# A change to a kernel

A Trainium2 kernel in Tile for eight cores. Each change is traced through the code before it is run; then its result is given, and at the end why.

## The inputs

From the reference program:

~~~python
kernel_name = 'mk_seq_postln_d1_jaxref_r8_30e129'
~~~

The reference program's inputs, by name, type and shape, before any split over the cores:

~~~text
L0_attn_x: bfloat16 [16, 512, 128]
L0_attn_w_qkv: bfloat16 [128, 384]
L0_attn_b_qkv: bfloat16 [384]
L0_attn_w_proj: bfloat16 [128, 128]
L0_attn_b_proj: bfloat16 [128]
L0_ffn_attn_nw: bfloat16 [128]
L0_ffn_attn_nb: bfloat16 [128]
L0_ffn_wg: bfloat16 [128, 8]
L0_ffn_inter_w: bfloat16 [8, 128, 512]
L0_ffn_inter_b: bfloat16 [8, 512]
L0_ffn_output_w: bfloat16 [8, 512, 128]
L0_ffn_output_b: bfloat16 [8, 128]
L0_ffn_res_inter_w: bfloat16 [128, 512]
L0_ffn_res_inter_b: bfloat16 [512]
L0_ffn_res_output_w: bfloat16 [512, 128]
L0_ffn_res_output_b: bfloat16 [128]
L0_ffn_res_coef: bfloat16 [128, 2]
~~~

## The kernel

This version passes the check below.

~~~python
import math
from contextlib import ExitStack, nullcontext
import concourse.tile as tile
from concourse import bass, mybir
from concourse.libnrt import (
    PhysicalAddress,
    get_dma_mask_from_physical,
    logical_to_physical_core_id,
)
F32 = mybir.dt.float32
BF = mybir.dt.bfloat16
F16 = mybir.dt.float16
I32 = mybir.dt.int32
ALU = mybir.AluOpType
AF = mybir.ActivationFunctionType
AX = mybir.AxisListType
NE = 8
NB = 15
ND = NB - NE
SL = NB * 64
CAP = 1024
ISQ = 128.0 ** -0.5
GROUP = [list(range(8))]
def input_shard_spec():
    cores = ("core_a", "core_b", "hbm")
    return {"L0_attn_x": (cores, None, None), "L0_ffn_inter_w": (cores, None, None),
            "L0_ffn_inter_b": (cores, None), "L0_ffn_output_w": (cores, None, None)}
def kernel(tc, ins, outs):
    nc = tc.nc
    V, S, G, PE, SP = nc.vector, nc.scalar, nc.gpsimd, nc.tensor, nc.sync
    out = outs[0]
    x = ins["L0_attn_x"]
    pid = nc.vector.partition_id()
    with ExitStack() as es:
        cp = es.enter_context(tc.tile_pool(name="const", bufs=1))
        wp = es.enter_context(tc.tile_pool(name="work", bufs=2))
        pp = es.enter_context(tc.psum_pool(name="ps", bufs=4))
        def ct(shape, dt, name):
            return cp.tile(shape, dt, name=name)
        def wt(shape, dt, name, bufs=None):
            return wp.tile(shape, dt, name=name)
        def ps(b, shape=(128, 512), dt=F32):
            return pp.tile(list(shape), dt, name=f"ps{b}", bufs=2 if b == "x" else 3)
        cnt_mine = ct([16, NE], F32, "cnt_mine")
        cnt_all = ct([16, 8, NE], F32, "cnt_all")
        recv = ct([128, 8, 2, 512], BF, "recv")
        xb = [ct([128, 4, 128], BF, f"xb{b}") for b in range(2)]
        SP.dma_start(out=xb[0][:], in_=x[0].rearrange("(p j) d -> p j d", j=4))
        wqkv = ct([128, 384], BF, "wqkv")
        S.dma_start(out=wqkv[:], in_=ins["L0_attn_w_qkv"][:, :])
        wpj = ct([128, 128], BF, "wpj")
        S.dma_start(out=wpj[:], in_=ins["L0_attn_w_proj"][:, :])
        bcol = ct([128, 3], BF, "bcol")
        SP.dma_start(out=bcol[:], in_=ins["L0_attn_b_qkv"].rearrange("(c p) -> p c", p=128))
        bprow = ct([1, 128], BF, "bprow")
        S.dma_start(out=bprow[:], in_=ins["L0_attn_b_proj"].rearrange("(o d) -> o d", o=1))
        SP.dma_start(out=xb[1][:], in_=x[1].rearrange("(p j) d -> p j d", j=4))
        ncol = ct([128, 2], BF, "ncol")
        SP.dma_start(out=ncol[:, 0:1], in_=ins["L0_ffn_attn_nw"].rearrange("(p o) -> p o", o=1))
        SP.dma_start(out=ncol[:, 1:2], in_=ins["L0_ffn_attn_nb"].rearrange("(p o) -> p o", o=1))
        w1r = ct([128, 512], BF, "w1r")
        SP.dma_start(out=w1r[:], in_=ins["L0_ffn_inter_w"][0])
        b1 = ct([1, 512], BF, "b1")
        SP.dma_start(out=b1[:], in_=ins["L0_ffn_inter_b"][:, :])
        Wm = ct([128, 1024], BF, "Wm")
        S.dma_start(out=Wm[:, 512:1024].rearrange("p (c m) -> p c m", c=4),
                    in_=ins["L0_ffn_output_w"][0].rearrange("(c p) m -> p c m", p=128))
        W = ct([128, NE, 1024], BF, "W")
        Wf = W[:].rearrange("p e i -> p (e i)")
        wgc = ct([128, 10], BF, "wgc")
        SP.dma_start(out=wgc[:, 0:8], in_=ins["L0_ffn_wg"][:, :])
        SP.dma_start(out=wgc[:, 8:10], in_=ins["L0_ffn_res_coef"][:, :])
        rb1 = ct([1, 512], BF, "rb1")
        SP.dma_start(out=rb1[:], in_=ins["L0_ffn_res_inter_b"].rearrange("(o d) -> o d", o=1))
        rw1r = ct([128, 512], BF, "rw1r")
        SP.dma_start(out=rw1r[:], in_=ins["L0_ffn_res_inter_w"][:, :])
        onesbf = ct([128, 128], BF, "onesbf")
        V.memset(onesbf[:], 1.0)
        identbf = ct([128, 128], BF, "identbf")
        G.affine_select(out=identbf[:], in_=onesbf[:], pattern=[[1, 128]], compare_op=ALU.is_equal,
                        fill=0.0, base=0, channel_multiplier=-1)
        ident32 = ct([128, 128], F32, "ident32")
        V.tensor_copy(ident32[:], identbf[:])
        ident16 = ct([128, 128], F16, "ident16")
        V.tensor_copy(ident16[:], identbf[:])
        ones32 = ct([16, 128], F32, "ones32")
        V.memset(ones32[:], 1.0 / 16.0)
        epsc = ct([128, 3], F32, "epsc")
        V.memset(epsc[:, 0:1], 1e-5)
        V.memset(epsc[:, 1:2], 1e-17)
        V.memset(epsc[:, 2:3], -math.log(2.0))
        avg32 = ct([128, 128], F32, "avg32")
        V.memset(avg32[:], 1.0 / 128.0)
        m64 = ct([128, NE], F32, "m64")
        V.memset(m64[:], -64.0)
        erank = ct([128, NE], F32, "erank")
        G.iota(erank[:], pattern=[[-1, NE]], base=NE, channel_multiplier=0, allow_small_or_imprecise_dtypes=True)
        lstrict = ct([128, 128], BF, "lstrict")
        G.affine_select(out=lstrict[:], in_=onesbf[:], pattern=[[1, 128]], compare_op=ALU.is_gt,
                        fill=0.0, base=0, channel_multiplier=-1)
        lincl = ct([128, 128], BF, "lincl")
        G.affine_select(out=lincl[:], in_=onesbf[:], pattern=[[1, 128]], compare_op=ALU.is_ge,
                        fill=0.0, base=0, channel_multiplier=-1)
        def late_setup():
            G.dma_start(out=rw2[:], in_=ins["L0_ffn_res_output_w"].rearrange("(c p) m -> p c m", p=128))
            G.iota(e64[:], pattern=[[64, NE]], base=0, channel_multiplier=0, allow_small_or_imprecise_dtypes=True)
            G.iota(kend[:], pattern=[[64, ND], [-64, NE]], base=448 - 64, channel_multiplier=0,
                   allow_small_or_imprecise_dtypes=True)
            G.iota(pidx[:], pattern=[[0, 1]], base=0, channel_multiplier=1, allow_small_or_imprecise_dtypes=True)
            G.iota(iota_s[:], pattern=[[1, SL]], base=0, channel_multiplier=0, allow_small_or_imprecise_dtypes=True)
            G.iota(sidx[:], pattern=[[128, 8]], base=0, channel_multiplier=1, allow_small_or_imprecise_dtypes=True)
            G.dma_start(out=rb2[0:1, :], in_=ins["L0_ffn_res_output_b"].rearrange("(o d) -> o d", o=1))
            G.dma_start(out=b2[0:8, :], in_=ins["L0_ffn_output_b"][:, :])
            G.memset(mhalf[:], -0.5)
            G.memset(phalf[:], 0.5)
            G.memset(rtab[:, 0:8], 1.0)
            G.memset(rtab[:, 8:16], 0.0)
        rw1 = ct([128, 512], BF, "rw1")
        rw2 = ct([128, 4, 128], BF, "rw2")
        rb2 = ct([128, 128], BF, "rb2")
        b2 = ct([128, 128], BF, "b2")
        for t in (rb2, b2):
            V.memset(t[:], 0.0)
        iota_s = ct([128, SL], F16, "iota_s")
        sidx = ct([128, 8], F32, "sidx")
        kend = ct([128, ND, NE], F32, "kend")
        e64 = ct([128, NE], F32, "e64")
        pidx = ct([128, 1], F32, "pidx")
        mhalf = ct([128, 8], F32, "mhalf")
        phalf = ct([128, 8], F32, "phalf")
        rtab = ct([16, 16], F32, "rtab")
        ncf = ct([128, 2], F32, "ncf")
        nw, nb = ncf[:, 0:1], ncf[:, 1:2]
        dcol = ct([128, 1], F32, "dcol")
        fa = ct([128, 128], BF, "fa")
        avgbf = ct([1, 128], BF, "avgbf")
        V.memset(avgbf[:], 1.0 / 128)
        mv_all = ct([128, 2, 4, 2], F32, "mv_all")
        L_all = ct([128, 2, 4, 10], F32, "L_all")
        m8_all = ct([128, 2, 4], F32, "m8_all")
        wgf = ct([128, 10], F32, "wgf")
        wgn = ct([128, 10], F32, "wgn")
        lb = ct([128, 10], F32, "lb")
        S.preload_act_table_set("natural_log_exp_and_others")
        wT = ct([128, 3, 128], BF, "wT")
        p0 = ps("x", (128, 3, 128), BF)
        for i in range(3):
            PE.transpose(p0[:, i], wqkv[:, i * 128:(i + 1) * 128], identbf[:])
        V.tensor_copy(wT[:], p0[:])
        p1 = ps("x", (128, 512))
        PE.matmul(p1[:, 0:128], lhsT=wT[:, 0], rhs=wT[:, 1], start=True, stop=True)
        PE.matmul(p1[:, 128:256], lhsT=wT[:, 2], rhs=wpj[:], start=True, stop=True)
        mq16 = ct([128, 128], F16, "mq16")
        wvp16 = ct([128, 128], F16, "wvp16")
        cb = ct([128, 1], F32, "cb")
        cvb = ct([128, 128], F32, "cvb")
        V.tensor_copy(mq16[:], p1[:, 0:128])
        S.copy(wvp16[:], p1[:, 128:256])
        p2 = ps("x", (128, 512))
        PE.matmul(p2[:, 256:257], lhsT=wT[:, 1], rhs=bcol[:, 0:1], start=True, stop=True)
        V.tensor_copy(cb[:], p2[:, 256:257])
        PE.matmul(p2[:, 384:512], lhsT=bcol[:, 2:3].to_broadcast([128, 128]), rhs=wpj[:], start=True, stop=False)
        PE.matmul(p2[:, 384:512], lhsT=onesbf[0:1, :], rhs=bprow[:], start=False, stop=True)
        V.tensor_copy(cvb[:], p2[:, 384:512])
        state = [dict(), dict()]
        def attention(b):
            st = state[b]
            xT = wt([128, 512], F16, "xT")
            pt = ps(b, (128, 512), BF)
            for j in range(4):
                PE.transpose(pt[:, j * 128:(j + 1) * 128], xb[b][:, j], identbf[:])
            V.tensor_copy(xT[:], pt[:])
            g16 = wt([128, 512], F16, "g16")
            pg = ps(b)
            PE.matmul(pg[:], lhsT=mq16[:], rhs=xT[:], start=True, stop=True)
            S.activation(g16[:], pg[:], AF.Identity, bias=cb[:])
            xcv = wt([128, 4, 128], F32, "xcv")
            G.tensor_tensor(xcv[:], xb[b][:], cvb[:].unsqueeze(1).to_broadcast([128, 4, 128]), op=ALU.add)
            nmax = wt([128, 4], BF, "nmax")
            for q in range(4):
                pq = ps(b)
                with tc.issue_after(state[0]["last_pq"].ins) if b else nullcontext():
                    st["last_pq"] = PE.matmul(pq[:], lhsT=g16[:, q * 128:(q + 1) * 128], rhs=xT[:], start=True, stop=True)
                with tc.issue_after(state[0]["last_max"].ins) if b else nullcontext():
                    st["last_max"] = V.tensor_reduce(nmax[:, q:q + 1], pq[:], axis=AX.X, op=ALU.max, negate=True)
            v16 = wt([128, 4, 129], F16, "v16")
            V.memset(v16[:, :, 128:129], 1.0)
            pv = ps(b, (128, 4, 128))
            for k in range(4):
                PE.matmul(pv[:, k], lhsT=xT[:, k * 128:(k + 1) * 128], rhs=wvp16[:], start=True, stop=True)
            S.copy(v16[:, :, 0:128], pv[:])
            pT = wt([128, 4, 512], F16, "pT")
            for k in range(4):
                pk = ps(b)
                PE.matmul(pk[:], lhsT=xT[:, k * 128:(k + 1) * 128], rhs=g16[:], start=True, stop=False)
                for q in range(4):
                    st["last_pk"] = PE.matmul(pk[:, q * 128:(q + 1) * 128], lhsT=nmax[:, q:q + 1].to_broadcast([128, 128]),
                              rhs=identbf[:], start=False, stop=(q == 3))
                st["last_exp"] = S.activation(pT[:, k], pk[:], AF.Exp, scale=ISQ)
            y = wt([128, 4, 128], F32, "y")
            rs = wt([128, 4], F32, "rs")
            bst = wt([128, 4, 6], F32, "bst")
            mv = mv_all[:, b]
            for h in range(2):
                pa = ps(b, (128, 2, 256))
                for i in range(2):
                    j = 2 * h + i
                    for k in range(4):
                        PE.matmul(pa[:, i, 0:129], lhsT=pT[:, k, j * 128:(j + 1) * 128], rhs=v16[:, k],
                                  start=(k == 0), stop=(k == 3))
                V.reciprocal(rs[:, 2 * h:2 * h + 2], pa[:, :, 128])
                for i in range(2):
                    j = 2 * h + i
                    V.scalar_tensor_tensor(y[:, j], pa[:, i, 0:128], rs[:, j:j + 1], xcv[:, j],
                                           op0=ALU.mult, op1=ALU.add)
                    V.bn_stats(bst[:, j], y[:, j])
                    V.bn_aggr(mv[:, j], bst[:, j])
            st.update(y=y, mv=mv)
        def logits(b):
            st = state[b]
            y, mv = st["y"], st["mv"]
            lv = wt([128, 4], F32, "lv")
            rr = wt([128, 4], F32, "rr")
            if b == 0:
                S.activation(lv[:], mv[:, :, 1], AF.Ln, bias=epsc[:, 1:2])
                st["rr_exp"] = S.activation(rr[:], lv[:], AF.Exp, scale=-0.5)
            else:
                G.tensor_scalar(lv[:], mv[:, :, 1], 1e-17, None, op0=ALU.add)
                G.tensor_tensor(rr[:], lv[:], mhalf[:, 0:4], op=ALU.pow)
            py = ps(b, (128, 4, 128))
            yT = wt([128, 512], F32, "yT")
            for h in range(2):
                for j in (2 * h, 2 * h + 1):
                    PE.transpose(py[:, j], y[:, j], ident32[:])
                S.copy(yT[:, h * 256:(h + 1) * 256], py[:, 2 * h:2 * h + 2].rearrange("p j t -> p (j t)"))
            pl = ps(b, (128, 4, 10))
            for j in range(4):
                PE.matmul(pl[:, j], lhsT=yT[:, j * 128:(j + 1) * 128], rhs=wgn[:], start=True, stop=True)
            nm1 = wt([128, 4], F32, "nm1")
            G.tensor_tensor(nm1[:], mv[:, :, 0], rr[:], op=ALU.mult)
            G.tensor_scalar(nm1[:], nm1[:], -1.0, 1.0, op0=ALU.mult, op1=ALU.add)
            z16 = wt([128, 4, 128], BF, "z16")
            for j in (0, 1):
                S.activation(z16[:, j], y[:, j], AF.Identity, bias=nm1[:, j:j + 1], scale=rr[:, j:j + 1])
            for j in (2, 3):
                G.tensor_scalar(z16[:, j], y[:, j], rr[:, j:j + 1], nm1[:, j:j + 1], op0=ALU.mult, op1=ALU.add)
            st.update(z16=z16, rr=rr, pl=pl)
        def transpose_z(b):
            st = state[b]
            pz = ps(b, (128, 512), BF)
            for j in range(4):
                PE.transpose(pz[:, j * 128:(j + 1) * 128], st["z16"][:, j], identbf[:])
            aT16 = wt([128, 512], BF, "aT16")
            S.copy(aT16[:], pz[:])
            st["aT16"] = aT16
        def fold_n():
            V.tensor_copy(ncf[:], ncol[:])
            V.tensor_tensor(dcol[:], nb, nw, op=ALU.subtract)
            V.tensor_scalar(dcol[:], dcol[:], 1.0 / 128, None, op0=ALU.mult)
            V.tensor_scalar(fa[:], identbf[:], nw, dcol[:], op0=ALU.mult, op1=ALU.add)
        def fold_g():
            G.tensor_scalar(wgf[:], wgc[:], nw, None, op0=ALU.mult)
            pw = ps("x", (128, 2, 10))
            with tc.issue_after(state[0]["last_pk"].ins):
                PE.matmul(pw[:, 0], lhsT=avg32[:], rhs=wgf[:], start=True, stop=True)
                PE.matmul(pw[:, 1], lhsT=ncol[:, 1:2].to_broadcast([128, 128]), rhs=wgc[:], start=True, stop=True)
            with tc.issue_after(state[0]["last_max"].ins):
                V.tensor_tensor(wgn[:], wgf[:], pw[:, 0], op=ALU.subtract)
                V.tensor_copy(lb[:], pw[:, 1])
        def fold_w(dst, w, b):
            pf = ps("x")
            PE.matmul(pf[:], lhsT=fa[:], rhs=w, start=True, stop=False)
            PE.matmul(pf[:], lhsT=avgbf[:], rhs=b, start=False, stop=True)
            S.copy(dst, pf[:])
        def routing(b):
            st = state[b]
            L = L_all[:, b]
            with tc.issue_after(state[0]["last_P"].ins) if b else nullcontext():
                V.tensor_tensor(L, st["pl"][:], st["rr"][:].unsqueeze(2).to_broadcast([128, 4, 10]), op=ALU.mult)
                V.tensor_tensor(L, L, lb[:].unsqueeze(1).to_broadcast([128, 4, 10]), op=ALU.add)
            L8 = L[:, :, 0:8]
            m8 = m8_all[:, b]
            V.tensor_reduce(m8, L8, axis=AX.X, op=ALU.max)
            m8b = m8.unsqueeze(2).to_broadcast([128, 4, 8])
            er = erank[:].unsqueeze(1).to_broadcast([128, 4, 8])
            t1 = wt([128, 4, 8], F32, "t1")
            V.tensor_tensor(t1[:], L8, m8b, op=ALU.is_equal)
            V.tensor_tensor(t1[:], t1[:], er, op=ALU.mult)
            ix = wt([128, 4], F32, "ix")
            V.tensor_reduce(ix[:], t1[:], axis=AX.X, op=ALU.max)
            mask = wt([128, 4, 8], BF, "mask")
            V.tensor_tensor(mask[:], er, ix[:].unsqueeze(2).to_broadcast([128, 4, 8]), op=ALU.is_equal)
            pc = ps(b, (128, 5, 8))
            for ji in range(4):
                PE.matmul(pc[:, 4], lhsT=onesbf[:], rhs=mask[:, ji], start=(ji == 0), stop=(ji == 3))
            for jo in range(4):
                for ji in range(4):
                    PE.matmul(pc[:, jo], lhsT=(lincl if ji < jo else lstrict)[:], rhs=mask[:, ji],
                              start=(ji == 0), stop=(ji == 3))
            loc = pc[:, 0:4]
            em = wt([128, 4], F32, "em")
            V.tensor_scalar(em[:], ix[:], -64.0, 512.0, op0=ALU.mult, op1=ALU.add)
            pad = wt([128, NE], I32, "pad")
            V.tensor_scalar(pad[:], pc[:, 4], -1.0, 63.0, op0=ALU.add, op1=ALU.max)
            V.tensor_scalar(pad[:], pad[:], -64, None, op0=ALU.bitwise_and)
            dd = wt([128, NE + 1], F32, "dd")
            V.memset(dd[:, 0:1], 448.0)
            V.tensor_tensor_scan(dd[:, 1:NE + 1], m64[:], pad[:], 448.0, op0=ALU.add, op1=ALU.add)
            bc = lambda t: t.unsqueeze(1).to_broadcast([128, 4, 8])
            t3 = wt([128, 4, 8], F32, "t3")
            V.tensor_tensor(t3[:], mask[:], loc, op=ALU.mult)
            rank = wt([128, 4], F32, "rank")
            V.tensor_reduce(rank[:], t3[:], axis=AX.X, op=ALU.add)
            t2 = wt([128, 4, 8], F32, "t2")
            V.tensor_tensor(t2[:], mask[:], bc(dd[:, 0:NE]), op=ALU.mult)
            dm = wt([128, 4], F32, "dm")
            V.tensor_reduce(dm[:], t2[:], axis=AX.X, op=ALU.add)
            V.tensor_tensor(em[:], em[:], rank[:], op=ALU.add)
            pos = wt([128, 4], F32, "pos")
            V.scalar_tensor_tensor(pos[:], rank[:], 64.0, dm[:], op0=ALU.is_ge, op1=ALU.mult)
            V.tensor_tensor(pos[:], pos[:], em[:], op=ALU.add)
            pos16 = wt([128, 4], F16, "pos16")
            V.tensor_copy(pos16[:], pos[:])
            cmp = wt([128, ND, NE], F32, "cmp")
            V.tensor_tensor(cmp[:], kend[:], dd[:, 1:NE + 1].unsqueeze(1).to_broadcast([128, ND, NE]), op=ALU.is_ge)
            ebs = wt([128, ND], F32, "ebs")
            V.tensor_reduce(ebs[:], cmp[:], axis=AX.X, op=ALU.add)
            ebi = wt([1, 8], I32, "ebi")
            V.tensor_scalar(ebi[:, 0:ND], ebs[0:1, :], 7.0, None, op0=ALU.min)
            wov = wt([128, ND, 1024], BF, "wov")
            for k in range(ND):
                reg = SP.value_load(ebi[0:1, k:k + 1], min_val=0, max_val=7)
                SP.dma_start(out=wov[:, k], in_=Wf[:, bass.ds(reg * 1024, 1024)])
            P = wt([128, 4, SL], BF, "P")
            for j in range(4):
                st["last_P"] = V.tensor_scalar(P[:, j], iota_s[:], pos[:, j:j + 1], None, op0=ALU.is_equal)
            pb = ps(b)
            for j in range(4):
                PE.matmul(pb[:, j * 128:(j + 1) * 128], lhsT=pos16[:, j:j + 1].to_broadcast([128, 128]),
                          rhs=ident16[:], start=True, stop=True)
            posb = wt([128, 512], F16, "posb")
            S.copy(posb[:], pb[:])
            e1 = wt([128, NB], BF, "e1")
            G.tensor_copy(e1[:, 0:8], identbf[:, 0:8])
            G.tensor_scalar(e1[:, 8:NB], ebs[:], 7.0, pidx[:], op0=ALU.min, op1=ALU.is_equal)
            cnt = wt([128, NE], F32, "cnt")
            S.copy(cnt[:], pc[:, 4])
            st.update(mask=mask, cnt=cnt, rank=rank, wov=wov, e1=e1, P=P, posb=posb)
        def gate():
            L = L_all[:].rearrange("p b j e -> p (b j) e")
            mv = mv_all[:].rearrange("p b j t -> p (b j) t")
            m8 = m8_all[:].rearrange("p b j -> p (b j)")
            lv = ct([128, 8], F32, "lv8")
            sd = ct([128, 8], F32, "sd")
            G.tensor_scalar(lv[:], mv[:, :, 1], 0.25, 0.25e-5, op0=ALU.mult, op1=ALU.add)
            G.tensor_tensor(sd[:], lv[:], phalf[:], op=ALU.pow)
            ef = ct([128, 8], F32, "ef")
            G.tensor_scalar(ef[:], mv[:, :, 1], 1e-5 / 4, 1e-10 / 4, op0=ALU.mult, op1=ALU.add)
            sub = ct([128, 8, 10], F32, "sub")
            G.tensor_tensor(sub[:, :, 0:8], L[:, :, 0:8], m8.unsqueeze(2).to_broadcast([128, 8, 8]), op=ALU.subtract)
            m2 = ct([128, 8], F32, "m2")
            den = ct([128, 8, 10], F32, "den")
            gs = ct([128, 2, 8], F32, "gs")
            with tc.issue_after(state[1]["last_P"].ins):
                V.tensor_tensor(m2[:], L[:, :, 8], L[:, :, 9], op=ALU.max)
                V.tensor_tensor(sub[:, :, 8:10], L[:, :, 8:10], m2[:].unsqueeze(2).to_broadcast([128, 8, 2]),
                                op=ALU.subtract)
                with tc.issue_after(state[1]["gelu_set"].ins):
                    S.activation(sub[:], sub[:], AF.Tanh, scale=0.5)
                V.tensor_scalar(den[:], sub[:], -1.0, 1.0, op0=ALU.mult, op1=ALU.add)
                V.reciprocal(den[:], den[:])
                V.scalar_tensor_tensor(sub[:], sub[:], 1.0, den[:], op0=ALU.add, op1=ALU.mult)
                V.tensor_reduce(gs[:, 0], sub[:, :, 0:8], axis=AX.X, op=ALU.add)
                V.tensor_reduce(gs[:, 1], sub[:, :, 8:10], axis=AX.X, op=ALU.add)
                V.reciprocal(gs[:], gs[:])
            g1 = ct([128, 2, 8], F32, "g1")
            G.tensor_tensor(g1[:], gs[:], sd[:].unsqueeze(1).to_broadcast([128, 2, 8]), op=ALU.mult)
            c0 = ct([128, 8], F32, "c0")
            G.tensor_tensor(c0[:], sub[:, :, 8], g1[:, 1], op=ALU.mult)
            c1 = ct([128, 8], F32, "c1")
            G.tensor_tensor(c1[:], sub[:, :, 9], g1[:, 1], op=ALU.mult)
            G.tensor_tensor(c1[:], c1[:], gs[:, 0], op=ALU.mult)
            for b in range(2):
                state[b].update(c0=c0[:, 4 * b:4 * b + 4], c1=c1[:, 4 * b:4 * b + 4], ef=ef[:, 4 * b:4 * b + 4])
        def build_c(b):
            st = state[b]
            C = wt([128, 8, 512], BF, "C")
            for s in range(8):
                eng = G if s in (3, 7) else V
                with tc.issue_after(state[1]["last_P"].ins) if eng is V else nullcontext():
                    eng.tensor_scalar(C[:, s], st["posb"][:], sidx[:, s:s + 1], None, op0=ALU.is_equal)
            st["C"] = C
        def resmlp_in(b):
            st = state[b]
            hr = wt([128, 4, 512], BF, "hr")
            for c in range(4):
                ph = ps("x")
                PE.matmul(ph[:], lhsT=rw1[:, c * 128:(c + 1) * 128], rhs=st["aT16"][:], start=True, stop=True)
                with tc.issue_after(state[1]["gelu_set"].ins):
                    S.activation(hr[:, c], ph[:], AF.Gelu_apprx_tanh)
            st["hr"] = hr
        def resmlp_out(b):
            st = state[b]
            hr = st["hr"]
            pr = ps("x", (128, 4, 128))
            for j in range(4):
                PE.matmul(pr[:, j], lhsT=onesbf[:], rhs=rb2[:], start=True, stop=False)
                for c in range(4):
                    PE.matmul(pr[:, j], lhsT=hr[:, c, j * 128:(j + 1) * 128], rhs=rw2[:, c], start=False, stop=(c == 3))
            t = wt([128, 4, 128], F32, "tmix")
            for j in range(4):
                V.scalar_tensor_tensor(t[:, j], pr[:, j], st["c0"][:, j:j + 1], st["y"][:, j], op0=ALU.mult, op1=ALU.add)
            st["t"] = t
        def experts(b):
            st = state[b]
            P, e1, wov = st["P"], st["e1"], st["wov"]
            xdT = wt([128, SL], BF, "xdT")
            for lo, hi in ((0, 512), (512, SL)):
                px = ps(b)
                for j in range(4):
                    PE.matmul(px[:, 0:hi - lo], lhsT=st["z16"][:, j], rhs=P[:, j, lo:hi], start=(j == 0), stop=(j == 3))
                if lo == 0:
                    S.copy(xdT[:, lo:hi], px[:, 0:hi - lo])
                elif b == 0:
                    S.copy(xdT[:, lo:hi], px[:, 0:hi - lo])
                else:
                    V.tensor_copy(xdT[:, lo:hi], px[:, 0:hi - lo])
            eo = [wt([128, 4, 128], BF, f"eo{g}") for g in range(2)]
            for g, (k0, k1) in enumerate(((0, NE), (NE, NB))):
                n = k1 - k0
                wsrc = W if g == 0 else wov
                eb = e1[:, k0:k1].unsqueeze(2).to_broadcast([128, n, 64])
                hT = wt([128, 4, 512], BF, "hT")
                for c in range(4):
                    ph = ps(b)
                    for i in range(n):
                        PE.matmul(ph[:, i * 64:(i + 1) * 64], lhsT=wsrc[:, i, c * 128:(c + 1) * 128],
                                  rhs=xdT[:, (k0 + i) * 64:(k0 + i + 1) * 64], start=True, stop=True)
                    with tc.issue_after(state[1]["gelu_set"].ins):
                        st["last_gelu"] = S.activation(hT[:, c, 0:n * 64], ph[:, 0:n * 64], AF.Gelu_apprx_tanh)
                po = ps(b)
                PE.matmul(po[:, 0:n * 64].rearrange("p (k s) -> p k s", s=64), lhsT=b2[:], rhs=eb, start=True, stop=False)
                for i in range(n):
                    for c in range(4):
                        PE.matmul(po[:, i * 64:(i + 1) * 64], lhsT=wsrc[:, i, 512 + c * 128:640 + c * 128],
                                  rhs=hT[:, c, i * 64:(i + 1) * 64], start=False, stop=(i == n - 1 and c == 3))
                eoT = wt([128, 512], BF, "eoT")
                if g == 0:
                    V.tensor_copy(eoT[:, 0:n * 64], po[:, 0:n * 64])
                else:
                    S.copy(eoT[:, 0:n * 64], po[:, 0:n * 64])
                pe = ps(b, (128, 4, 128), BF)
                for s in range(4):
                    w_ = min(128, n * 64 - s * 128)
                    PE.transpose(pe[0:w_, s], eoT[:, s * 128:s * 128 + w_], identbf[:])
                if g == 0:
                    V.tensor_copy(eo[0][:], pe[:])
                else:
                    V.tensor_copy(eo[1][:, 0:3], pe[:, 0:3])
                    V.tensor_copy(eo[1][0:64, 3], pe[0:64, 3])
            st["eo"] = eo
        def combine(b, off):
            st = state[b]
            mask, C, eo = st["mask"], st["C"], st["eo"]
            t6 = wt([128, 4, 8], F32, "t6")
            V.tensor_tensor(t6[:], mask[:], off.unsqueeze(1).to_broadcast([128, 4, 8]), op=ALU.mult)
            gl = wt([128, 4], F32, "gl")
            V.tensor_reduce(gl[:], t6[:], axis=AX.X, op=ALU.add)
            V.tensor_tensor(gl[:], gl[:], st["rank"][:], op=ALU.add)
            cm = wt([128, 4], F32, "cm")
            V.scalar_tensor_tensor(cm[:], gl[:], float(CAP), st["c1"], op0=ALU.is_lt, op1=ALU.mult)
            o = wt([128, 4, 128], F32, "o")
            bst = wt([128, 4, 6], F32, "bst2")
            mv = wt([128, 4, 2], F32, "mv2")
            rr = wt([128, 4], F32, "rr2")
            vv = wt([128, 4], F32, "vv2")
            o16 = recv[:, 0, b].rearrange("p (j d) -> p j d", j=4)
            pm = [ps("x" if b == 0 else 0, (128, 2, 128)) for h in range(2)]
            nm = wt([128, 4], F32, "nm2")
            for sl in (range(4), range(4, 8)):
                for j in range(4):
                    for s in sl:
                        n = 128 if s < 7 else 64
                        PE.matmul(pm[j // 2][:, j % 2], lhsT=C[0:n, s, j * 128:(j + 1) * 128], rhs=eo[s // 4][0:n, s % 4],
                                  start=(s == 0 and j % 2 == 0), stop=(s == 7 and j % 2 == 1))
            for h in range(2):
                hs = slice(2 * h, 2 * h + 2)
                for j in (2 * h, 2 * h + 1):
                    V.scalar_tensor_tensor(o[:, j], pm[h][:, j % 2], cm[:, j:j + 1], st["t"][:, j],
                                           op0=ALU.mult, op1=ALU.add)
                    V.bn_stats(bst[:, j], o[:, j])
                    V.bn_aggr(mv[:, j], bst[:, j])
                V.tensor_tensor(vv[:, hs], mv[:, hs, 1], st["ef"][:, hs], op=ALU.add)
                if b == 0:
                    G.tensor_tensor(rr[:, hs], vv[:, hs], mhalf[:, 0:2], op=ALU.pow)
                else:
                    if h == 0:
                        with tc.issue_after(st["last_gelu"].ins):
                            ln_set = S.preload_act_table_set("natural_log_exp_and_others")
                    with tc.issue_after(ln_set.ins):
                        S.activation(vv[:, hs], vv[:, hs], AF.Ln)
                        S.activation(rr[:, hs], vv[:, hs], AF.Exp, scale=-0.5)
                V.tensor_scalar(o16[:, 2 * h], o[:, 2 * h], mv[:, 2 * h, 0:1], rr[:, 2 * h:2 * h + 1],
                                op0=ALU.subtract, op1=ALU.mult)
                j = 2 * h + 1
                V.scalar_tensor_tensor(nm[:, j:j + 1], mv[:, j, 0:1], -1.0, rr[:, j:j + 1], op0=ALU.mult, op1=ALU.mult)
                S.activation(o16[:, j], o[:, j], AF.Identity, bias=nm[:, j:j + 1], scale=rr[:, j:j + 1])
        def send(b, h, cc):
            lo, hi = h * 256, h * 256 + 256
            sem = cc.sems[2 + 2 * b + h]
            for arm in tc.SwitchCoreId([mybir.EngineType.Pool, mybir.EngineType.SP], n=128):
                r = arm.logical % 8
                base = arm.logical - r
                if r == 0:
                    srcs = 0
                    for k in range(1, 8):
                        src = logical_to_physical_core_id(base + k, arm.node_id_4)
                        srcs += get_dma_mask_from_physical(src, int(arm) % 128).bit_count()
                    cc.wait_inc(sem, srcs, acquire=[recv[:, 1:8, b, lo:hi]])
                    SP.dma_start(
                        out=out.rearrange("(r b) (p f) d -> b p r (f d)", b=2, p=128)[b][:, :, lo:hi],
                        in_=recv[:, :, b, lo:hi])
                else:
                    dst = logical_to_physical_core_id(base, arm.node_id_4)
                    pa = PhysicalAddress.from_phys(dst, node_id=arm.node_id_4)
                    cc.remote_dma(recv[:, r, b, lo:hi], recv[:, 0, b, lo:hi], remote_sem=sem, pid=pa.pnc,
                                  routing_id=pa.rid, dma_engine_mask=get_dma_mask_from_physical(int(arm) % 128, dst))
        with tc.collective(replica_groups=GROUP, shared_outs=[cnt_all[:], recv[:], W[:]], sems=6) as cc:
            fold_n()
            attention(0)
            fold_w(Wm[:, 0:512], w1r[:], b1[:])
            inc = cc.remote_dma_broadcast_einops(W[:], Wm[:], remote_sem=cc.sems[1], repeat="R p f -> S p R f")
            cc.wait_inc(cc.sems[1], inc, acquire=[W[:]])
            fold_g()
            logits(0)
            transpose_z(0)
            with tc.high_priority(offset=-150):
                late_setup()
                fold_w(rw1[:], rw1r[:], rb1[:])
            routing(0)
            attention(1)
            with tc.issue_after(state[1]["last_exp"].ins), tc.issue_after(state[0]["rr_exp"].ins):
                state[1]["gelu_set"] = S.preload_act_table_set("gelu_apprx_tanh_and_others")
            logits(1)
            resmlp_in(0)
            transpose_z(1)
            routing(1)
            gate()
            V.tensor_tensor(cnt_mine[:], state[0]["cnt"][0:16, :], state[1]["cnt"][0:16, :], op=ALU.add)
            inc = cc.remote_dma_broadcast_einops(cnt_all[:], cnt_mine[:], remote_sem=cc.sems[0], repeat="R p f -> S p R f")
            cc.wait_inc(cc.sems[0], inc, acquire=[cnt_all[:]])
            experts(0)
            resmlp_out(0)
            build_c(0)
            resmlp_in(1)
            build_c(1)
            experts(1)
            resmlp_out(1)
            sel = wt([16, 8, NE], F32, "sel")
            V.tensor_tensor(sel[:], cnt_all[:], rtab[:, bass.ds(8 - pid, 8)].unsqueeze(2).to_broadcast([16, 8, NE]), op=ALU.mult)
            pre = wt([16, NE], F32, "pre")
            V.tensor_reduce(pre[:], sel[:].rearrange("p r e -> p e r"), axis=AX.X, op=ALU.add)
            pf = ps("x", (128, NE))
            PE.matmul(pf[:], lhsT=ones32[:], rhs=pre[:], start=True, stop=True)
            off0 = wt([128, NE], F32, "off0")
            V.tensor_copy(off0[:], pf[:])
            off1 = wt([128, NE], F32, "off1")
            V.tensor_tensor(off1[:], off0[:], state[0]["cnt"][:], op=ALU.add)
            combine(0, off0[:])
            send(0, 0, cc)
            send(0, 1, cc)
            combine(1, off1[:])
            send(1, 0, cc)
            send(1, 1, cc)
~~~

## The check

Each version is built for the chip and then run in the instruction-level simulator with its race detector on. The run must end, and the outputs must be finite and agree with the reference within bounds. A version can fail by a data race, a semaphore race, a deadlock, NaN or inf, wrong values, a read of memory that it has not written, or a refusal by the build. The simulator fills memory that was never written with NaN and refuses most reads of bytes that still belong to an earlier tile. Tile gives a tile its slot at its first write; tiles of one tag take their slots in the order in which the code first writes them, while other ready work may be reordered; a deadlock over slots is found when the kernel is built.

## Change 1, to the kernel above

~~~diff
--- before.py
+++ after.py
@@ -102,19 +102,20 @@
         G.affine_select(out=lincl[:], in_=onesbf[:], pattern=[[1, 128]], compare_op=ALU.is_ge,
                         fill=0.0, base=0, channel_multiplier=-1)
         def late_setup():
-            G.dma_start(out=rw2[:], in_=ins["L0_ffn_res_output_w"].rearrange("(c p) m -> p c m", p=128))
-            G.iota(e64[:], pattern=[[64, NE]], base=0, channel_multiplier=0, allow_small_or_imprecise_dtypes=True)
-            G.iota(kend[:], pattern=[[64, ND], [-64, NE]], base=448 - 64, channel_multiplier=0,
-                   allow_small_or_imprecise_dtypes=True)
-            G.iota(pidx[:], pattern=[[0, 1]], base=0, channel_multiplier=1, allow_small_or_imprecise_dtypes=True)
-            G.iota(iota_s[:], pattern=[[1, SL]], base=0, channel_multiplier=0, allow_small_or_imprecise_dtypes=True)
-            G.iota(sidx[:], pattern=[[128, 8]], base=0, channel_multiplier=1, allow_small_or_imprecise_dtypes=True)
-            G.dma_start(out=rb2[0:1, :], in_=ins["L0_ffn_res_output_b"].rearrange("(o d) -> o d", o=1))
-            G.dma_start(out=b2[0:8, :], in_=ins["L0_ffn_output_b"][:, :])
-            G.memset(mhalf[:], -0.5)
-            G.memset(phalf[:], 0.5)
-            G.memset(rtab[:, 0:8], 1.0)
-            G.memset(rtab[:, 8:16], 0.0)
+            with tc.issue_after(state[1]["xcv"].ins):
+                G.dma_start(out=rw2[:], in_=ins["L0_ffn_res_output_w"].rearrange("(c p) m -> p c m", p=128))
+                G.iota(e64[:], pattern=[[64, NE]], base=0, channel_multiplier=0, allow_small_or_imprecise_dtypes=True)
+                G.iota(kend[:], pattern=[[64, ND], [-64, NE]], base=448 - 64, channel_multiplier=0,
+                       allow_small_or_imprecise_dtypes=True)
+                G.iota(pidx[:], pattern=[[0, 1]], base=0, channel_multiplier=1, allow_small_or_imprecise_dtypes=True)
+                G.iota(iota_s[:], pattern=[[1, SL]], base=0, channel_multiplier=0, allow_small_or_imprecise_dtypes=True)
+                G.iota(sidx[:], pattern=[[128, 8]], base=0, channel_multiplier=1, allow_small_or_imprecise_dtypes=True)
+                G.dma_start(out=rb2[0:1, :], in_=ins["L0_ffn_res_output_b"].rearrange("(o d) -> o d", o=1))
+                G.dma_start(out=b2[0:8, :], in_=ins["L0_ffn_output_b"][:, :])
+                G.memset(mhalf[:], -0.5)
+                G.memset(phalf[:], 0.5)
+                G.memset(rtab[:, 0:8], 1.0)
+                G.memset(rtab[:, 8:16], 0.0)
         rw1 = ct([128, 512], BF, "rw1")
         rw2 = ct([128, 4, 128], BF, "rw2")
         rb2 = ct([128, 128], BF, "rb2")
@@ -175,7 +176,8 @@
             PE.matmul(pg[:], lhsT=mq16[:], rhs=xT[:], start=True, stop=True)
             S.activation(g16[:], pg[:], AF.Identity, bias=cb[:])
             xcv = wt([128, 4, 128], F32, "xcv")
-            G.tensor_tensor(xcv[:], xb[b][:], cvb[:].unsqueeze(1).to_broadcast([128, 4, 128]), op=ALU.add)
+            with tc.issue_after(state[0]["fa"].ins):
+                st["xcv"] = G.tensor_tensor(xcv[:], xb[b][:], cvb[:].unsqueeze(1).to_broadcast([128, 4, 128]), op=ALU.add)
             nmax = wt([128, 4], BF, "nmax")
             for q in range(4):
                 pq = ps(b)
@@ -243,7 +245,7 @@
             for j in (0, 1):
                 S.activation(z16[:, j], y[:, j], AF.Identity, bias=nm1[:, j:j + 1], scale=rr[:, j:j + 1])
             for j in (2, 3):
-                G.tensor_scalar(z16[:, j], y[:, j], rr[:, j:j + 1], nm1[:, j:j + 1], op0=ALU.mult, op1=ALU.add)
+                st["z16_last"] = G.tensor_scalar(z16[:, j], y[:, j], rr[:, j:j + 1], nm1[:, j:j + 1], op0=ALU.mult, op1=ALU.add)
             st.update(z16=z16, rr=rr, pl=pl)
         def transpose_z(b):
             st = state[b]
@@ -254,12 +256,13 @@
             S.copy(aT16[:], pz[:])
             st["aT16"] = aT16
         def fold_n():
-            V.tensor_copy(ncf[:], ncol[:])
-            V.tensor_tensor(dcol[:], nb, nw, op=ALU.subtract)
-            V.tensor_scalar(dcol[:], dcol[:], 1.0 / 128, None, op0=ALU.mult)
-            V.tensor_scalar(fa[:], identbf[:], nw, dcol[:], op0=ALU.mult, op1=ALU.add)
+            G.tensor_copy(ncf[:], ncol[:])
+            G.tensor_tensor(dcol[:], nb, nw, op=ALU.subtract)
+            G.tensor_scalar(dcol[:], dcol[:], 1.0 / 128, None, op0=ALU.mult)
+            state[0]["fa"] = G.tensor_scalar(fa[:], identbf[:], nw, dcol[:], op0=ALU.mult, op1=ALU.add)
         def fold_g():
-            G.tensor_scalar(wgf[:], wgc[:], nw, None, op0=ALU.mult)
+            with tc.issue_after(state[0]["fa"].ins):
+                G.tensor_scalar(wgf[:], wgc[:], nw, None, op0=ALU.mult)
             pw = ps("x", (128, 2, 10))
             with tc.issue_after(state[0]["last_pk"].ins):
                 PE.matmul(pw[:, 0], lhsT=avg32[:], rhs=wgf[:], start=True, stop=True)
@@ -352,10 +355,12 @@
             m8 = m8_all[:].rearrange("p b j -> p (b j)")
             lv = ct([128, 8], F32, "lv8")
             sd = ct([128, 8], F32, "sd")
-            G.tensor_scalar(lv[:], mv[:, :, 1], 0.25, 0.25e-5, op0=ALU.mult, op1=ALU.add)
-            G.tensor_tensor(sd[:], lv[:], phalf[:], op=ALU.pow)
+            with tc.issue_after(state[1]["z16_last"].ins):
+                G.tensor_scalar(lv[:], mv[:, :, 1], 0.25, 0.25e-5, op0=ALU.mult, op1=ALU.add)
+                G.tensor_tensor(sd[:], lv[:], phalf[:], op=ALU.pow)
             ef = ct([128, 8], F32, "ef")
-            G.tensor_scalar(ef[:], mv[:, :, 1], 1e-5 / 4, 1e-10 / 4, op0=ALU.mult, op1=ALU.add)
+            with tc.issue_after(state[1]["z16_last"].ins):
+                G.tensor_scalar(ef[:], mv[:, :, 1], 1e-5 / 4, 1e-10 / 4, op0=ALU.mult, op1=ALU.add)
             sub = ct([128, 8, 10], F32, "sub")
             G.tensor_tensor(sub[:, :, 0:8], L[:, :, 0:8], m8.unsqueeze(2).to_broadcast([128, 8, 8]), op=ALU.subtract)
             m2 = ct([128, 8], F32, "m2")
@@ -379,7 +384,7 @@
             G.tensor_tensor(c0[:], sub[:, :, 8], g1[:, 1], op=ALU.mult)
             c1 = ct([128, 8], F32, "c1")
             G.tensor_tensor(c1[:], sub[:, :, 9], g1[:, 1], op=ALU.mult)
-            G.tensor_tensor(c1[:], c1[:], gs[:, 0], op=ALU.mult)
+            state[1]["pool_last"] = G.tensor_tensor(c1[:], c1[:], gs[:, 0], op=ALU.mult)
             for b in range(2):
                 state[b].update(c0=c0[:, 4 * b:4 * b + 4], c1=c1[:, 4 * b:4 * b + 4], ef=ef[:, 4 * b:4 * b + 4])
         def build_c(b):
@@ -387,7 +392,7 @@
             C = wt([128, 8, 512], BF, "C")
             for s in range(8):
                 eng = G if s in (3, 7) else V
-                with tc.issue_after(state[1]["last_P"].ins) if eng is V else nullcontext():
+                with tc.issue_after(state[1]["last_P"].ins if eng is V else state[1]["pool_last"].ins):
                     eng.tensor_scalar(C[:, s], st["posb"][:], sidx[:, s:s + 1], None, op0=ALU.is_equal)
             st["C"] = C
         def resmlp_in(b):
@@ -535,10 +540,11 @@
             logits(0)
             transpose_z(0)
             with tc.high_priority(offset=-150):
-                late_setup()
                 fold_w(rw1[:], rw1r[:], rb1[:])
             routing(0)
             attention(1)
+            with tc.high_priority(offset=200):
+                late_setup()
             with tc.issue_after(state[1]["last_exp"].ins), tc.issue_after(state[0]["rr_exp"].ins):
                 state[1]["gelu_set"] = S.preload_act_table_set("gelu_apprx_tanh_and_others")
             logits(1)
~~~

### Trace

1. The hunks in order.
 - `late_setup`: its twelve GpSimd instructions go inside `tc.issue_after(state[1]["xcv"].ins)`. They write `rw2, e64, kend, pidx, iota_s, sidx, rb2, b2, mhalf, phalf, rtab`, all in the bufs=1 const pool.
 - `attention`: the `xcv` add is named and placed after `state[0]["fa"]`.
 - `logits`: the last z16 scale is named `z16_last`.
 - `fold_n`: four instructions move from VectorE to GpSimd (`ncf, dcol, fa`).
 - `fold_g`: the `wgf` product is queued after `fa`.
 - `gate`: `lv8, sd, ef` are queued after `state[1]["z16_last"]`, and the last `c1` product is named `pool_last`.
 - `build_c`: slices 3 and 7 are queued after `pool_last`.
 - Body: `late_setup()` leaves its place before `routing(0)` and is called after `attention(1)`, at `high_priority(offset=200)`.
 No shape, tag, PSUM bank or semaphore count changes.

2. `late_setup` edge: does the name exist when it is used? `state[1]["xcv"]` is set in `attention(1)`, and the new call follows `attention(1)`, so the lookup succeeds. That need is what places the call so late in the trace.

3. `xcv` edge: `state[0]["fa"]` is set by `fold_n()`, the first call in the collective block, before `attention(0)`. Both ends are on GpSimd and `fa` needs only `ncol` and `identbf`, neither of which depends on `xcv`. The edge points backwards in the trace and forms no cycle.

4. `fold_n` on GpSimd: are the operands legal? `ncf` [128,2] F32 from `ncol` BF, `dcol` [128,1] F32, `identbf` [128,128] BF, `fa` BF: all are `ct` tiles in SBUF, and none is PSUM. The scalars `nw` and `dcol[:]` are both F32 [128,1]. The unchanged `G.tensor_scalar(z16[:, j], y[:, j], rr[...], nm1[...])` has the same form, with two per-partition scalars. `dcol` is read as scalar by the instruction right after its writer; each core uses only its own 16 partitions there, and Tile supplies any wait on this tracked dependency. Legal.

5. `ncol` columns 0 and 1 are written by two SP DMAs before the collective block. `G.tensor_copy(ncf[:], ncol[:])` reads both, and Tile tracks the dependency. `fold_w(Wm...)` reads `fa` on TensorE after it in trace order, so the cross-engine wait is generated.

6. `gate` edges: `state[1]["z16_last"]` comes from `logits(1)`, traced before `gate()`. The loop `for j in (2, 3)` leaves the name on j=3. Could the edge close a circle with `gelu_set`? `z16_last` needs `rr(1)`, `nm1(1)` and `y(1)`, and none of these waits on `gate`. No circle is found.

7. `build_c`: for s=3 and s=7 the edge goes to `pool_last`, set in `gate()`, which is traced before `build_c(0)`. `c1` needs `gs`, which needs the VectorE work after `last_P` of half 1 and a Tanh after `gelu_set`. Nothing in that chain reads `C`. The edges run forwards.

8. The moved call: who writes the bytes of its tiles before their first read? The body now traces `fold_n, attention(0), fold_w, broadcast, fold_g, logits(0), transpose_z(0), fold_w(rw1), routing(0), attention(1), late_setup, logits(1), ...`.
 - `mhalf`: `logits(0)` takes the b==0 branch with Ln and Exp, so the first read is in `logits(1)`, after the call.
 - `phalf`: first read in `gate()`, after.
 - `rw2, rb2, b2, sidx, rtab`: first read in `resmlp_out`, `experts`, `build_c` and `sel`, after. The zeroing of `rb2` and `b2` by `V.memset(t[:], 0.0)` stays ahead of their DMAs.
 - `e64`: no printed reader.
 - `kend, iota_s, pidx`: these remain for `routing`.

9. `routing(0)`, traced before the call, holds three reads.
 - `V.tensor_tensor(cmp[:], kend[:], dd[:, 1:NE + 1]...)` reads `kend`, [128,7,8] F32.
 - `V.tensor_scalar(P[:, j], iota_s[:], pos[:, j:j + 1], ...)` reads `iota_s`, [128,960] F16, for j=0..3.
 - `G.tensor_scalar(e1[:, 8:NB], ebs[:], 7.0, pidx[:], ...)` reads `pidx`, [128,1] F32.
 Is there another writer? The only writes to these names are the three `G.iota` lines in `late_setup`. The `ct(...)` lines only declare the tiles. `V.memset` in the loop covers `rb2` and `b2` alone. So at the trace point of `routing(0)` none of the three has been written.

10. Can `tc.high_priority(offset=200)` bring the writes ahead of the reads? Dependencies come from the tile access history in the order the code is traced: a later write to bytes already read is a write-after-read and must follow the read. Priority orders only ready work, so the iota of `kend` is held behind the `cmp` of half 0. The edge on `xcv(1)` also adds a predecessor to the iotas and never an edge from an iota to `cmp`. The suspicion stands.

11. First trip of the failure: `cmp` of half 0 reads `kend` with no earlier write. Its slot is to be given at its first write, so there are no defined bytes behind the read; memory never written is NaN in the simulator. The consequence would run on: `ebs` counts from unwritten comparison inputs, `ebi` feeds `SP.value_load` and the choice of overflow weights, and P from `iota_s` would carry no valid dispatch. `routing(1)`, traced after the call, would read good tables, but half 0 has already gone wrong.

12. Other form of the same fault: the builder may notice at the read that the tile has no slot, or the wait for the slot may become circular, since the first write waits for the read. The printed lines do not decide how the builder words this; in each case the root is a read before the first write.

13. Weighing. The GpSimd moves, the named edges and the `gate` and `build_c` ordering hold. The reads of `kend`, `iota_s` and `pidx` in `routing(0)` ahead of their only writer are certain on every schedule, with `kend` the first traced. The forecast is failure by a read of memory that was never written; a build-time refusal or deadlock is the lesser possibility.

Verdict before the run: it reads memory that it has not written, or goes out of bounds (chance of passing: 3 in 100).

### Result

The version read memory that it had not written, or went out of bounds.

~~~text
concourse.bass_interp.WorkerFailure: Worker process crashed during simulation: 3 (exit code 1), 5 (exit code 1), 8 (exit code 1)
Worker 3 raised RuntimeError: Attempt to read data for sbuf tensor kend_169 (id: 40) accessed memory that's uninitialized
(The other workers' errors are in this exception's `raised`, and on stderr.)
~~~

## Trying a fix

Step 9 found this fault and step 11 its first trip: `kend_169` in worker 3's message is the `kend` tile read by `cmp` in `routing(0)`. Its iota, with those of `iota_s` and `pidx`, must be traced first, behind `state[0]["xcv"]`; `late_setup` can keep the rest.

~~~diff
--- before.py
+++ after.py
@@ -102,12 +102,14 @@
         G.affine_select(out=lincl[:], in_=onesbf[:], pattern=[[1, 128]], compare_op=ALU.is_ge,
                         fill=0.0, base=0, channel_multiplier=-1)
+        def route_tables():
+            with tc.issue_after(state[0]["xcv"].ins):
+                G.iota(kend[:], pattern=[[64, ND], [-64, NE]], base=448 - 64, channel_multiplier=0,
+                       allow_small_or_imprecise_dtypes=True)
+                G.iota(pidx[:], pattern=[[0, 1]], base=0, channel_multiplier=1, allow_small_or_imprecise_dtypes=True)
+                G.iota(iota_s[:], pattern=[[1, SL]], base=0, channel_multiplier=0, allow_small_or_imprecise_dtypes=True)
         def late_setup():
             with tc.issue_after(state[1]["xcv"].ins):
                 G.dma_start(out=rw2[:], in_=ins["L0_ffn_res_output_w"].rearrange("(c p) m -> p c m", p=128))
                 G.iota(e64[:], pattern=[[64, NE]], base=0, channel_multiplier=0, allow_small_or_imprecise_dtypes=True)
-                G.iota(kend[:], pattern=[[64, ND], [-64, NE]], base=448 - 64, channel_multiplier=0,
-                       allow_small_or_imprecise_dtypes=True)
-                G.iota(pidx[:], pattern=[[0, 1]], base=0, channel_multiplier=1, allow_small_or_imprecise_dtypes=True)
-                G.iota(iota_s[:], pattern=[[1, SL]], base=0, channel_multiplier=0, allow_small_or_imprecise_dtypes=True)
                 G.iota(sidx[:], pattern=[[128, 8]], base=0, channel_multiplier=1, allow_small_or_imprecise_dtypes=True)
                 G.dma_start(out=rb2[0:1, :], in_=ins["L0_ffn_res_output_b"].rearrange("(o d) -> o d", o=1))
@@ -541,4 +543,5 @@
             transpose_z(0)
             with tc.high_priority(offset=-150):
+                route_tables()
                 fold_w(rw1[:], rw1r[:], rb1[:])
             routing(0)
~~~

The three tables are now written in the trace before `routing(0)`, so each read gets a tracked dependency on its iota. `state[0]["xcv"]` is set by `attention(0)`, and `xcv` needs none of the tables, so no circle forms. The other tiles of `late_setup` are first read from `logits(1)` on. No tile or semaphore count changes. The remaining risk is a fault in the new GpSimd order that the first one hid; it weighs little. Chance of passing: 91 in 100.

The patched version passed the check.

The run confirms that the fault is cured; the patched version was not run on a chip. The patch gives up part of the change: the three iotas wait for the half-0 `xcv`, at offset -150 instead of 200. In the cause, "must be traced first, behind `state[0]["xcv"]`" overstates: only the trace order is needed. The whole of `late_setup` could instead move before `routing(0)` with the edge on `state[0]["xcv"]`, since `state[1]["xcv"]` is not set there yet; that form was not run.

## Why change 1 failed

Tile takes dependencies from the order in which the code accesses a tile; this rests on the code order and Tile's tracked accesses. Before the change, `late_setup()` was traced ahead of `routing(0)`, so the reads in `routing(0)` were ordered after the iotas. A chip would have the same fault: half 0 would compare against whatever bytes SBUF held, so `ebs`, and from it the overflow-weight index, could be wrong (inferred, not run).

The trace in hindsight. The forecast was right, by the right cause. Steps 8 to 10 decided it: step 9 lists the readers and their only writers, step 10 shows that priority cannot lift a later write over an earlier read. Recounted: twelve GpSimd instructions in `late_setup`, `kend` [128,7,8], `iota_s` width 15 × 64 = 960, four trips over `P`; all agree.

The result settles step 12's doubt: the build did not refuse the kernel and no deadlock was found; the simulator stopped at the read. Step 12 rested on unseen builder behaviour and said so. Step 11's NaN path was not reached, as the read itself was refused. The moves to GpSimd and the `gate` and `build_c` edges stay in the patched version, which supports steps 4, 6 and 7.

To carry over. When a setup block is moved later in a Tile kernel, list every tile it writes and find each one's first reader in code order; a priority offset does not put a later-traced write before an earlier-traced read.
